# A change to a kernel

A Trainium2 kernel in raw Bass. Each change is traced through the code before it is run; then its result is given, and at the end why.

## The inputs

From the reference program:

~~~python
kernel_name = 'mk_adaln_ffn_d1_seqx_r2_61f93a'
_drawn_inputs = setup_inputs
def setup_inputs(seed: int=0):
    np.random.seed(seed)
    _w = jnp.asarray
    def _rec_inputs():
        import jax
        import jax.numpy as jnp
        _rk = jax.random.key(seed)
        x = -7.109e-05 + 0.9999 * jax.random.normal(jax.random.fold_in(_rk, 1), (8, 512, 2048), jnp.float32)
        _lenS = 512 - jax.random.randint(jax.random.fold_in(_rk, 7), (8,), 0, max(1, 512 // 4) + 1, jnp.int32)
        _lenS2 = 512 - jax.random.randint(jax.random.fold_in(_rk, 8), (8,), 0, max(1, 512 // 4) + 1, jnp.int32)
        itok_B_4_50 = jax.random.randint(jax.random.fold_in(_rk, 11), (8,), 4, 51, jnp.int32)
        return (x, itok_B_4_50)
    x, itok_B_4_50 = _rec_inputs()
    def _L0_cond_setup():
        import jax, jax.numpy as jnp
        import numpy as np
        RANK = 16
        ALPHA = 16.0
        SCALING = ALPHA / RANK
        key = jax.random.key(seed)
        k1, k2, k3, k4 = jax.random.split(key, 4)
        batch, n_tok, d_in, d_out, n_adapters, rank = (8, 1024, 2048, 2048, 64, RANK)
        x = jax.random.normal(k1, (batch, n_tok, d_in), dtype=jnp.float32)
        A = jax.random.normal(k2, (n_adapters, d_out, rank), dtype=jnp.float32) * 0.02
        B = jax.random.normal(k3, (n_adapters, rank, d_in), dtype=jnp.float32)
        adapter_ids = jax.random.randint(k4, (batch,), 0, n_adapters, dtype=jnp.int32)
        return {'x': x, 'A': A, 'B': B, 'adapter_ids': adapter_ids}
    _L0_cond_all = _L0_cond_setup()
    _L0_cond_in = {k: v for k, v in _L0_cond_all.items() if k in ('A', 'B')}
    del _L0_cond_all
    def _L0_ffn_setup():
        import jax, jax.numpy as jnp
        import numpy as np
        BATCH, TOK, DIM, OUT = (4, 1024, 2048, 2048)
        E, R, TOP_K = (8, 16, 2)
        SCALING = 16.0 / R
        key = jax.random.key(seed)
        ks = jax.random.split(key, 6)
        return {'x': jax.random.normal(ks[0], (BATCH, TOK, DIM), dtype=jnp.float32), 'W_base': jax.random.normal(ks[1], (OUT, DIM), dtype=jnp.float32) / np.sqrt(DIM), 'b_base': jax.random.normal(ks[2], (OUT,), dtype=jnp.float32) * 0.01, 'W_gate': jax.random.normal(ks[3], (E, DIM), dtype=jnp.float32) * 0.01, 'A': jax.random.normal(ks[4], (E, R, DIM), dtype=jnp.float32) / np.sqrt(DIM), 'B': jax.random.normal(ks[5], (OUT, OUT // OUT * R * 0 + R), dtype=jnp.float32)[None].repeat(E, 0) * 0.0 + jax.random.normal(ks[5], (E, OUT, R), dtype=jnp.float32) * 0.02}
    _L0_ffn_all = _L0_ffn_setup()
    _L0_ffn_in = {k: v for k, v in _L0_ffn_all.items() if k in ('W_base', 'b_base', 'W_gate', 'A', 'B')}
    del _L0_ffn_all
    return {'x': x, 'itok_B_4_50': itok_B_4_50, 'L0_cond_A': _L0_cond_in['A'], 'L0_cond_B': _L0_cond_in['B'], 'L0_ffn_W_base': _L0_ffn_in['W_base'], 'L0_ffn_b_base': _L0_ffn_in['b_base'], 'L0_ffn_W_gate': _L0_ffn_in['W_gate'], 'L0_ffn_A': _L0_ffn_in['A'], 'L0_ffn_B': _L0_ffn_in['B']}
def setup_inputs(seed=0):
    import zlib
    import numpy as np
    out = dict(_drawn_inputs(seed))
    spreads = {}
    factors = {'L0_ffn_b_base': 8.0}
    for name, (base, spread) in spreads.items():
        noise = np.random.default_rng([zlib.crc32(name.encode()), seed]).standard_normal(out[name].shape)
        drawn = base * np.exp(spread * noise) if base else spread * noise
        out[name] = jnp.asarray(drawn.astype(out[name].dtype))
    for name, factor in factors.items():
        out[name] = (out[name] * factor).astype(out[name].dtype)
    return out
~~~

## The kernel

This version passes the check below.

~~~python
from contextlib import ExitStack
import concourse.bass as bass
from concourse import mybir
F32 = mybir.dt.float32
BF16 = mybir.dt.bfloat16
I32 = mybir.dt.int32
ALU = mybir.AluOpType
ACT = mybir.ActivationFunctionType
AX_X = mybir.AxisListType.X
P = 128
BATCH, TOK, DIM = 8, 512, 2048
RANK = 16
EXPERTS = 8
CH = DIM // P
QUARTERS = 4
QW = DIM // QUARTERS
QC = CH // QUARTERS
STRIPS = 4
SUB = TOK // P
PARTS = 3
HOLD = RANK + EXPERTS
SPREAD = RANK + 2 * EXPERTS
TOP_K = 2
TIE = 2.0 ** -120
EG = EXPERTS * RANK + EXPERTS
QUAD = P // 4
PAIR = 2 * RANK
ROUNDS = BATCH // STRIPS
X_SLOTS = 12
B_SLOTS = 2
Z_SLOTS = 3
WARM_UP = 6
SP_GATHERS, ACT_GATHERS, POOL_GATHERS = (0, 1, 2), (3, 4, 5), (6, 7)
def place(b):
    return 2 * (b % STRIPS) + b // STRIPS
def quarters(b, *which):
    return [(b, q) for q in which]
def chunks(b, first, end):
    return [(b, c) for c in range(first, end)]
STORE_ORDER = (quarters(0, 0, 1, 2) + quarters(1, 0, 1, 2) + quarters(2, 0, 1) + quarters(0, 3) + quarters(1, 3)
               + quarters(2, 2, 3) + [(b, q) for b in range(3, BATCH) for q in range(QUARTERS)])
X_SLOT = {}
X_TURN = {}
for k in range(BATCH * QUARTERS):
    at = divmod(k, QUARTERS)
    X_SLOT[at] = k if k < X_SLOTS else X_SLOT[STORE_ORDER[k - X_SLOTS]]
    X_TURN[at] = 1 if k < X_SLOTS else X_TURN[STORE_ORDER[k - X_SLOTS]] + 1
OUT_ORDER = (chunks(0, 0, 12) + chunks(1, 0, 12) + chunks(2, 0, 8) + chunks(0, 12, 16) + chunks(1, 12, 16)
             + chunks(2, 8, 16) + [(b, c) for b in range(3, BATCH) for c in range(CH)])
OUT_BANK = ([0, 1, 2, 3, 4, 0, 1, 2, 4, 0, 1, 2]
            + [3, 0, 1, 2, 4, 0, 1, 2, 3, 4, 0, 1]
            + [2, 3, 0, 1, 2, 3, 0, 1] + [4, 5, 2, 3] + [0, 1, 4, 5]
            + [4, 5, 0, 1, 2, 3, 4, 5]
            + [0, 1, 2, 3, 4, 5, 0, 1, 2, 3, 4, 5, 0, 1, 2, 3]
            + [4, 5, 0, 1, 4, 5, 0, 1, 2, 3, 4, 5, 0, 1, 2, 3]
            + [(4 + n) % 6 for n in range((BATCH - 5) * CH)])
OUT_NUMBER = {at: n for n, at in enumerate(OUT_ORDER)}
OUT_BEFORE = [max([m for m in range(n) if OUT_BANK[m] == OUT_BANK[n]], default=None) for n in range(BATCH * CH)]
SETS = [(0, 0), (1, 0), (2, 0), (0, 1), (3, 0), (1, 1), (2, 1), (3, 1)]
def adaln_ffn_kernel(nc, xT, ids, A, B, WT, bias, EgT, BeT, fold, spread, block8, rank_desc, ident, out):
    with ExitStack() as ctx:
        def sb(name, shape, dt=F32):
            return ctx.enter_context(nc.sbuf_tensor(name, shape, dt))
        def ps(name):
            return ctx.enter_context(nc.psum_tensor(name, [P, TOK], F32))
        def sem(name):
            return ctx.enter_context(nc.semaphore(name))
        x_sb = sb("x_sb", [P, X_SLOTS, QC, TOK])
        m_sb = sb("m_sb", [P, ROUNDS, QUARTERS, STRIPS, QW])
        w_ring = m_sb[:, 1, :, :, :]
        early = m_sb[:, 0, 2:4, :, :].rearrange("p q s n -> p (q s n)")
        eg_sb = early[:, 0:CH * EG].rearrange("p (c n) -> p c n", c=CH)
        own_at = CH * EG
        ranks_sb = early[:, own_at:own_at + P]
        heads_sb = early[:, own_at + P:own_at + P + BATCH * SPREAD].rearrange("p (b h) -> p b h", b=BATCH)
        ht_at = own_at + P + BATCH * SPREAD
        ht_sb = early[:, ht_at:ht_at + P]
        block8_sb = early[:, ht_at + P:ht_at + 2 * P].rearrange("p (i r) -> p i r", r=RANK)
        desc_at = ht_at + 2 * P
        desc_raw = early[:, desc_at:desc_at + SUB * EXPERTS].rearrange("p (s e) -> p s e", s=SUB)
        lg_at = desc_at + (SUB + 2) * EXPERTS
        spread_sb = early[:, lg_at:lg_at + RANK]
        desc2 = early[:, desc_at + SUB * EXPERTS:desc_at + (SUB + 2) * EXPERTS].rearrange("p (k e) -> p k e", k=2)
        a_raw = m_sb[:, 0, 1, :, :].rearrange("p s n -> p (s n)").rearrange("p (b c r) -> p b c r", b=BATCH, c=CH)
        a_sb = sb("a_sb", [P, CH, BATCH, RANK])
        b_raw = sb("b_raw", [P, B_SLOTS, CH, RANK])
        b_sb = sb("b_sb", [P, B_SLOTS, CH, 2, RANK])
        be_sb = sb("be_sb", [P, DIM])
        g_sb = sb("g_sb", [P, QUARTERS, QW])
        bias_sb = sb("bias_sb", [P, CH])
        ids_sb = sb("ids_sb", [1, BATCH], I32)
        fold_raw = sb("fold_raw", [P, ROUNDS, P], BF16)
        fold_sb = sb("fold_sb", [P, ROUNDS, P])
        mask_sb = sb("mask_sb", [P, 2, RANK])
        hd_sb = sb("hd_sb", [P, BATCH, 2, RANK])
        head_sb = sb("head_sb", [P, BATCH, HOLD])
        desc_sb = sb("desc_sb", [P, STRIPS, EXPERTS])
        ident_sb = sb("ident_sb", [P, P])
        bx_sb = sb("bx_sb", [P, TOK])
        z_sb = sb("z_sb", [P, SUB, EXPERTS, RANK])
        zt_sb = sb("zt_sb", [P, Z_SLOTS, TOK])
        ties = sb("ties", [P, STRIPS, EXPERTS, EXPERTS])
        shift_sb = sb("shift_sb", [P, SUB, EXPERTS])
        exp_sb = sb("exp_sb", [P, SUB, EXPERTS])
        apart = sb("apart", [P, SUB, EXPERTS, EXPERTS])
        goes_first = apart
        ahead = sb("ahead", [P, SUB, EXPERTS, EXPERTS])
        rank_sb = sb("rank_sb", [P, SUB, EXPERTS])
        kept = sb("kept", [P, SUB, EXPERTS])
        route = sb("route", [P, SUB, EXPERTS])
        top = sb("top", [P, SUB])
        total = sb("total", [P, SUB])
        share = sb("share", [P, SUB])
        out_ps = [ps(f"out_ps{i}") for i in range(4)]
        g_ps = [ps(f"g_ps{i}") for i in range(2)]
        bx_ps = ps("bx_ps")
        tok_ps = ps("tok_ps")
        out_bank = out_ps + g_ps
        m_bank = [out_ps] * 4 + [g_ps + [tok_ps, bx_ps]] + [out_ps] * 3
        hl_ps = tok_ps[:, 0:EG]
        h_ps = bx_ps[:, 0:P]
        heads_ps = tok_ps[:, 0:BATCH * SPREAD]
        head_ps = heads_ps.rearrange("p (b h) -> p b h", b=BATCH)
        hold_ps = tok_ps[:, 0:SUB * HOLD].rearrange("p (s h) -> p s h", s=SUB)
        ids_loaded = sem("ids_loaded")
        a_loaded = sem("a_loaded")
        a_pooled = sem("a_pooled")
        be_loaded = sem("be_loaded")
        eg_loaded = sem("eg_loaded")
        consts_loaded = sem("consts_loaded")
        ident_loaded = sem("ident_loaded")
        b_loaded = [sem(f"b_loaded{i}") for i in range(B_SLOTS)]
        b_ready = sem("b_ready")
        a_dve = sem("a_dve")
        a_act = sem("a_act")
        w_loaded = [sem(f"w_loaded{i}") for i in range(QUARTERS)]
        x_loaded = [sem(f"x_loaded{i}") for i in range(X_SLOTS)]
        x_stored = [sem(f"x_stored{i}") for i in range(X_SLOTS)]
        w_used = sem("w_used")
        warm_ready = sem("warm_ready")
        desc_step = sem("desc_step")
        tables_ready = sem("tables_ready")
        own_ready = sem("own_ready")
        hl_done = sem("hl_done")
        ht_ready = sem("ht_ready")
        lg_ready = sem("lg_ready")
        h_done = sem("h_done")
        hd_ready = sem("hd_ready")
        head_done = sem("head_done")
        head_ready = sem("head_ready")
        g_ready = sem("g_ready")
        m_done = sem("m_done")
        m_ready = sem("m_ready")
        bx_done = sem("bx_done")
        bx_ready = sem("bx_ready")
        hold_done = sem("hold_done")
        step = sem("step")
        shifted = sem("shifted")
        exp_ready = sem("exp_ready")
        z_ready = sem("z_ready")
        zt_done = sem("zt_done")
        zt_ready = sem("zt_ready")
        out_done = sem("out_done")
        out_ready = sem("out_ready")
        N_CONSTS = 6
        block = ctx.enter_context(nc.Block())
        def gather_a(eng, b, loaded):
            index = eng.value_load(ids_sb[0:1, b:b + 1], min_val=0, max_val=A.shape[0] - 1)
            p = place(b)
            eng.dma_start(a_raw[:, p:p + 1, :, :], A[bass.ds(index, 1)].rearrange("a p c r -> p a c r")).then_inc(loaded, 16)
        def pack_a(s, copy):
            part = slice(s * QC, (s + 1) * QC)
            return copy(a_sb[:, part, :, :], a_raw[:, :, part, :].rearrange("p b c r -> p c b r"))
        def x_chunk(b, c):
            return x_sb[:, X_SLOT[b, c // QC], c % QC, :]
        @block.sync
        def _(sp):
            sp.dma_start(ids_sb[:, :], ids).then_inc(ids_loaded, 16)
            def load_w(q, s):
                if q > 0:
                    sp.wait_ge(w_used, (q - 1) * QUARTERS + s + 1)
                sp.dma_start(w_ring[:, s, :, :], WT[q, s]).then_inc(w_loaded[s], 16)
            load_w(0, 0)
            sp.wait_ge(ids_loaded, 16)
            for b in SP_GATHERS:
                gather_a(sp, b, a_loaded)
            for s in range(1, QUARTERS):
                load_w(0, s)
            def load_b(b):
                slot = b % B_SLOTS
                index = sp.value_load(ids_sb[0:1, b:b + 1], min_val=0, max_val=B.shape[0] - 1)
                if b >= B_SLOTS:
                    sp.wait_ge(b_ready, b - B_SLOTS + 1)
                sp.dma_start(b_raw[:, slot:slot + 1, :, :], B[bass.ds(index, 1)].rearrange("a p c r -> p a c r")).then_inc(b_loaded[slot], 16)
            def load_x(b, q):
                sp.dma_start(x_sb[:, X_SLOT[b, q], :, :], xT[b, q]).then_inc(x_loaded[X_SLOT[b, q]], 16)
            sp.dma_start(eg_sb, EgT).then_inc(eg_loaded, 16)
            load_w(1, 0)
            sp.dma_start(be_sb[:, :], BeT).then_inc(be_loaded, 16)
            load_w(1, 1)
            load_b(0)
            load_x(0, 0)
            load_w(1, 2)
            load_x(0, 1)
            load_w(1, 3)
            load_x(0, 2)
            load_w(2, 0)
            load_x(0, 3)
            load_w(2, 1)
            load_b(1)
            load_x(1, 0)
            load_w(2, 2)
            load_x(1, 1)
            load_w(2, 3)
            load_x(1, 2)
            load_x(1, 3)
            load_w(3, 0)
            load_b(2)
            load_x(2, 0)
            load_w(3, 1)
            load_x(2, 1)
            load_w(3, 2)
            load_x(2, 2)
            load_w(3, 3)
            load_x(2, 3)
            stores = [0] * X_SLOTS
            def store(b, q, pieces=(QC,)):
                slot = X_SLOT[b, q]
                c = 0
                for n in pieces:
                    sp.wait_ge(out_ready, OUT_NUMBER[b, q * QC + c + n - 1] + 1)
                    sp.dma_start(out[b, q, :, c:c + n, :], x_sb[:, slot, c:c + n, :]).then_inc(x_stored[slot], 16)
                    c += n
                    stores[slot] += 1
            def refill(k):
                slot = X_SLOT[STORE_ORDER[k]]
                b, q = divmod(k + X_SLOTS, QUARTERS)
                sp.wait_ge(x_stored[slot], 16 * X_TURN[STORE_ORDER[k]])
                if q == 0:
                    load_b(b)
                load_x(b, q)
            REFILLS = BATCH * QUARTERS - X_SLOTS
            for k, (b, q) in enumerate(STORE_ORDER):
                if k == BATCH * QUARTERS - 1:
                    store(b, q, (QC // 2,) + (1,) * (QC // 2))
                elif b >= BATCH - 2:
                    store(b, q, (QC // 2,) * 2)
                else:
                    store(b, q)
                if 0 < k <= REFILLS:
                    refill(k - 1)
            for slot in range(X_SLOTS):
                sp.wait_ge(x_stored[slot], 16 * stores[slot])
        @block.gpsimd
        def _(pool):
            pool.wait_ge(ids_loaded, 16)
            for b in POOL_GATHERS:
                gather_a(pool, b, a_pooled)
            pool.wait_ge(consts_loaded, 16 * N_CONSTS)
            pool.tensor_copy(fold_sb[:, :, :], fold_raw[:, :, :]).then_inc(tables_ready, 1)
            for k in range(2):
                pool.tensor_copy(desc2[:, k, :], desc_raw[:, 0, :]).then_inc(desc_step, 1)
            pool.wait_ge(desc_step, 2)
            doubled = desc2.rearrange("p k e -> p (k e)")
            for s in range(STRIPS):
                pool.tensor_copy(desc_sb[:, s, :], doubled[:, EXPERTS - 2 * s:2 * EXPERTS - 2 * s]).then_inc(desc_step, 1)
            for b in range(BATCH):
                slot = b % B_SLOTS
                pool.wait_ge(b_loaded[slot], 16 * (b // B_SLOTS + 1))
                if b >= B_SLOTS:
                    pool.wait_ge(bx_done, b - B_SLOTS + 1)
                pool.tensor_copy(b_sb[:, slot, :, :, :], b_raw[:, slot, :, :].unsqueeze(2).to_broadcast([P, CH, 2, RANK])).then_inc(b_ready, 1)
        @block.scalar
        def _(act):
            act.wait_ge(ids_loaded, 16)
            for b in ACT_GATHERS:
                gather_a(act, b, a_loaded)
            act.dma_start(ident_sb[:, :], ident).then_inc(ident_loaded, 16)
            act.dma_start(bias_sb[:, :], bias).then_inc(consts_loaded, 16)
            act.dma_start(fold_raw[0:PARTS * QUAD, :, :], fold).then_inc(consts_loaded, 16)
            act.dma_start(fold_raw[PARTS * QUAD:P, :, :], fold[0:QUAD]).then_inc(consts_loaded, 16)
            act.dma_start(block8_sb, block8).then_inc(consts_loaded, 16)
            act.dma_start(desc_raw, rank_desc).then_inc(consts_loaded, 16)
            act.dma_start(spread_sb, spread).then_inc(consts_loaded, 16)
            act.wait_ge(a_loaded, 16 * (BATCH - len(POOL_GATHERS)))
            act.wait_ge(a_pooled, 16 * len(POOL_GATHERS))
            for s in (1, 3):
                pack_a(s, lambda o, i: act.activation(o, i, ACT.Copy)).then_inc(a_act, 1)
            def copy_g(q):
                act.wait_ge(w_used, (q + 1) * QUARTERS)
                act.activation(g_sb[:, q, :], g_ps[q % 2][:, :], ACT.Copy).then_inc(g_ready, 1)
            def copy_m(q, g):
                n = SETS.index((q, g))
                act.wait_ge(m_done, n + 1)
                for s in range(STRIPS):
                    act.activation(m_sb[:, g, q, s, :], m_bank[n][s][:, :], ACT.Copy).then_inc(m_ready, 1)
            def copy_bx(b):
                act.wait_ge(bx_done, b + 1)
                if b > 0:
                    act.wait_ge(hold_done, b)
                act.activation(bx_sb[:, :], bx_ps[:, :], ACT.Copy).then_inc(bx_ready, 1)
            def exp(b):
                act.wait_ge(shifted, b + 1)
                act.activation(exp_sb[:, :, :], shift_sb[:, :, :], ACT.Exp).then_inc(exp_ready, 1)
            def copy_zt(b):
                act.wait_ge(zt_done, b + 1)
                act.activation(zt_sb[:, b % Z_SLOTS, :], bx_ps[:, :], ACT.Copy).then_inc(zt_ready, 1)
            copy_g(0)
            copy_m(0, 0)
            copy_g(1)
            copy_m(1, 0)
            copy_bx(0)
            exp(0)
            copy_g(2)
            copy_zt(0)
            copy_bx(1)
            copy_m(2, 0)
            exp(1)
            copy_zt(1)
            copy_bx(2)
            copy_m(0, 1)
            exp(2)
            copy_zt(2)
            copy_g(3)
            copy_m(3, 0)
            copy_bx(3)
            copy_m(1, 1)
            exp(3)
            copy_zt(3)
            copy_bx(4)
            copy_m(2, 1)
            exp(4)
            copy_zt(4)
            copy_bx(5)
            copy_m(3, 1)
            exp(5)
            copy_zt(5)
            for b in range(6, BATCH):
                copy_bx(b)
                exp(b)
                copy_zt(b)
        @block.vector
        def _(dve):
            for t in range(SUB):
                dve.memset(z_sb[:, t, :, :], 0.0).then_inc(warm_ready, 1)
            dve.wait_ge(a_loaded, 16 * (BATCH - len(POOL_GATHERS)))
            dve.wait_ge(a_pooled, 16 * len(POOL_GATHERS))
            for s in (0, 2):
                pack_a(s, dve.tensor_copy).then_inc(a_dve, 1)
            dve.wait_ge(consts_loaded, 16 * N_CONSTS)
            dve.tensor_scalar(ranks_sb.rearrange("p (k r) -> p k r", r=RANK), spread_sb.unsqueeze(1).to_broadcast([P, P // RANK, RANK]),
                              2.0, None, ALU.mult).then_inc(own_ready, 1)
            dve.tensor_tensor(heads_sb[:, :, 0:RANK], spread_sb.unsqueeze(1).to_broadcast([P, BATCH, RANK]), block8_sb, ALU.mult).then_inc(
                own_ready, 1)
            dve.tensor_reduce(mask_sb[:, :, :], block8_sb.rearrange("p (i e) r -> p e r i", e=2), AX_X, ALU.add).then_inc(
                tables_ready, 1)
            pairs = [P, STRIPS, EXPERTS, EXPERTS]
            dve.wait_ge(desc_step, 2 + STRIPS)
            dve.tensor_tensor(goes_first[:, :, :, :], desc_sb[:, :, :].unsqueeze(2).to_broadcast(pairs),
                              desc_sb[:, :, :].unsqueeze(3).to_broadcast(pairs), ALU.is_gt).then_inc(desc_step, 1)
            dve.wait_ge(desc_step, 3 + STRIPS)
            dve.tensor_scalar(ties[:, :, :, :], goes_first[:, :, :, :], -TIE, None, ALU.mult).then_inc(tables_ready, 1)
            dve.wait_ge(hl_done, 1)
            dve.tensor_copy(ht_sb, hl_ps[:, 0:P]).then_inc(ht_ready, 1)
            gates = [P, BATCH, EXPERTS]
            for k in range(2):
                at = RANK + k * EXPERTS
                dve.scalar_tensor_tensor(out=heads_sb[:, :, at:at + EXPERTS], in0=hl_ps[:, P:EG].unsqueeze(1).to_broadcast(gates), scalar=0.5,
                                         in1=block8_sb[:, :, 0:1].to_broadcast(gates), op0=ALU.mult, op1=ALU.mult).then_inc(lg_ready, 1)
            dve.wait_ge(h_done, 1)
            dve.wait_ge(tables_ready, 2)
            dve.tensor_tensor(hd_sb[:, :, :, :],
                              h_ps.rearrange("p (b r) -> p b r", b=BATCH).unsqueeze(2).to_broadcast([P, BATCH, 2, RANK]),
                              mask_sb[:, :, :].unsqueeze(1).to_broadcast([P, BATCH, 2, RANK]), ALU.mult).then_inc(hd_ready, 1)
            dve.wait_ge(head_done, 1)
            dve.tensor_copy(head_sb[:, :, 0:RANK], head_ps[:, :, 0:RANK]).then_inc(head_ready, 1)
            turned = RANK + EXPERTS
            stride = ROUNDS * SPREAD - 2
            by_strip = tok_ps[:, turned:turned + STRIPS * stride].rearrange("p (s k) -> p s k", s=STRIPS)
            head_by_strip = head_sb[:, :, :].rearrange("p (s g) h -> p s g h", g=ROUNDS)
            for g in range(ROUNDS):
                at = g * SPREAD
                dve.tensor_copy(head_by_strip[:, :, g, RANK:HOLD], by_strip[:, :, at:at + EXPERTS]).then_inc(head_ready, 1)
            def wide(x):
                return x.unsqueeze(2).to_broadcast([P, SUB, EXPERTS])
            N_STEPS = 8
            def routing(b):
                count = [0]
                def then(ins):
                    count[0] += 1
                    ins.then_inc(step, 1)
                    dve.wait_ge(step, b * N_STEPS + count[0])
                dve.wait_ge(hold_done, b + 1)
                logits = hold_ps[:, :, RANK:HOLD]
                square = [P, SUB, EXPERTS, EXPERTS]
                then(dve.tensor_reduce(top[:, :], logits, AX_X, ALU.max))
                dve.tensor_tensor(shift_sb[:, :, :], logits, wide(top[:, :]), ALU.subtract).then_inc(shifted, 1)
                dve.wait_ge(shifted, b + 1)
                then(dve.tensor_tensor(apart[:, :, :, :], shift_sb[:, :, :].unsqueeze(2).to_broadcast(square),
                                       shift_sb[:, :, :].unsqueeze(3).to_broadcast(square), ALU.subtract))
                then(dve.tensor_tensor(ahead[:, :, :, :], apart[:, :, :, :],
                                       ties[:, b % STRIPS, :, :].unsqueeze(1).to_broadcast(square), ALU.is_gt))
                then(dve.tensor_reduce(rank_sb[:, :, :], ahead[:, :, :, :], AX_X, ALU.add))
                dve.wait_ge(exp_ready, b + 1)
                then(dve.scalar_tensor_tensor(out=kept[:, :, :], in0=rank_sb[:, :, :], scalar=float(TOP_K), in1=exp_sb[:, :, :],
                                              op0=ALU.is_lt, op1=ALU.mult))
                then(dve.tensor_reduce(total[:, :], kept[:, :, :], AX_X, ALU.add))
                then(dve.reciprocal(share[:, :], total[:, :]))
                then(dve.tensor_tensor(route[:, :, :], kept[:, :, :], wide(share[:, :]), ALU.mult))
                assert count[0] == N_STEPS
                if b > 0:
                    dve.wait_ge(zt_done, b)
                for t in range(SUB):
                    dve.tensor_tensor(z_sb[:, t, :, :],
                                      hold_ps[:, t, 0:RANK].unsqueeze(1).to_broadcast([P, EXPERTS, RANK]),
                                      route[:, t, :].unsqueeze(2).to_broadcast([P, EXPERTS, RANK]), ALU.mult).then_inc(z_ready, 1)
            def finish(b, first, end):
                for c in range(first, end):
                    n = OUT_NUMBER[b, c]
                    dve.wait_ge(out_done, n + 1)
                    x = x_chunk(b, c)
                    dve.scalar_tensor_tensor(out=x, in0=out_bank[OUT_BANK[n]][:, :], scalar=bias_sb[:, c:c + 1], in1=x,
                                             op0=ALU.add, op1=ALU.add).then_inc(out_ready, 1)
            dve.wait_ge(tables_ready, 3)
            routing(0)
            finish(0, 0, 8)
            routing(1)
            finish(0, 8, 12)
            finish(1, 0, 4)
            routing(2)
            finish(1, 4, 12)
            finish(2, 0, 8)
            finish(0, 12, 16)
            finish(1, 12, 16)
            routing(3)
            finish(2, 8, 16)
            for b in range(3, BATCH - 1):
                first = 4 if b < 5 else 5
                finish(b, 0, first)
                routing(b + 1)
                finish(b, first, CH)
            finish(BATCH - 1, 0, CH)
        @block.tensor
        def _(pe):
            pe.wait_ge(warm_ready, SUB)
            warm = z_sb[:, :, :, :].rearrange("p t e r -> p (t e r)")
            for n in range(WARM_UP):
                pe.matmul(out_ps[0][:, :], warm[:, 0:P], warm, start=True, stop=True)
            def multiply_w(q, s):
                if q >= 2 and s == 0:
                    pe.wait_ge(g_ready, q - 1)
                pe.wait_ge(w_loaded[s], 16 * (q + 1))
                if q == 0:
                    pe.wait_ge(a_act if s % 2 else a_dve, s // 2 + 1)
                for i in range(QC):
                    c = s * QC + i
                    mm = pe.matmul(g_ps[q % 2][:, :], a_sb[:, c, :, :].rearrange("p b r -> p (b r)"), w_ring[:, s, i, :], start=(c == 0), stop=(c == CH - 1))
                mm.then_inc(w_used, 1)
            def multiply_m(q, g):
                n = SETS.index((q, g))
                pe.wait_ge(g_ready, q + 1)
                part = slice(q * QW, (q + 1) * QW)
                for s in range(STRIPS):
                    rows = slice(s * QUAD, (s + 1) * QUAD)
                    pe.matmul(m_bank[n][s][:, :], fold_sb[rows, g, :], g_sb[rows, q, :], start=True, stop=False)
                for s in range(STRIPS):
                    for i in range(STRIPS):
                        rows = slice(i * QUAD, (i + 1) * QUAD)
                        j = (i + s) % STRIPS
                        mm = pe.matmul(m_bank[n][s][j * QUAD:(j + 1) * QUAD, :],
                                       hd_sb[rows, ROUNDS * s + g, :, :].rearrange("p e r -> p (e r)"), be_sb[rows, part],
                                       start=False, stop=True)
                mm.then_inc(m_done, 1)
            def multiply_b(b):
                for q in range(QUARTERS):
                    pe.wait_ge(x_loaded[X_SLOT[b, q]], 16 * X_TURN[b, q])
                pe.wait_ge(b_ready, b + 1)
                if b > 0:
                    pe.wait_ge(zt_ready, b)
                for c in range(CH):
                    j = c % STRIPS
                    pair = b_sb[:, b % B_SLOTS, c, :, :].rearrange("p k r -> p (k r)")
                    mm = pe.matmul(bx_ps[QUAD * j:QUAD * (j + 1), :], pair, x_chunk(b, c), start=(c < STRIPS), stop=(c >= CH - STRIPS))
                mm.then_inc(bx_done, 1)
            def multiply_head(b):
                pe.wait_ge(bx_ready, b + 1)
                if b > 0:
                    pe.wait_ge(z_ready, SUB * b)
                for t in range(SUB):
                    mm = pe.matmul(hold_ps[:, t, :], bx_sb[:, t * P:(t + 1) * P], head_sb[:, place(b), :], start=True, stop=True)
                mm.then_inc(hold_done, 1)
            def turn_z(b):
                for t in range(SUB):
                    pe.wait_ge(z_ready, b * SUB + t + 1)
                    mm = pe.transpose(bx_ps[:, t * P:(t + 1) * P], z_sb[:, t, :, :].rearrange("p e r -> p (e r)"), ident_sb[:, :])
                mm.then_inc(zt_done, 1)
            def outputs_left(b, c):
                pe.wait_ge(out_ready, OUT_NUMBER[b, c] + 1)
            def set_copied(q, g, strips=STRIPS):
                pe.wait_ge(m_ready, STRIPS * SETS.index((q, g)) + strips)
            def multiply_out(b, first, end):
                for c in range(first, end):
                    n = OUT_NUMBER[b, c]
                    if c == 0:
                        pe.wait_ge(zt_ready, b + 1)
                    if OUT_BEFORE[n] is not None:
                        pe.wait_ge(out_ready, OUT_BEFORE[n] + 1)
                    pe.matmul(out_bank[OUT_BANK[n]][:, :], m_sb[:, b // STRIPS, c // QC, b % STRIPS, (c % QC) * P:(c % QC + 1) * P],
                              zt_sb[:, b % Z_SLOTS, :], start=True, stop=True).then_inc(out_done, 1)
            def multiply_out_behind(q, g, b, first):
                for k in range(STRIPS):
                    assert OUT_BANK[OUT_NUMBER[b, first + k]] == k
                    set_copied(q, g, k + 1)
                    multiply_out(b, first + k, first + k + 1)
            for s in range(QUARTERS):
                multiply_w(0, s)
            multiply_w(1, 0)
            pe.wait_ge(eg_loaded, 16)
            for c in range(CH):
                mm = pe.matmul(hl_ps, a_sb[:, c, :, :].rearrange("p b r -> p (b r)"), eg_sb[:, c, :], start=(c == 0), stop=(c == CH - 1))
            mm.then_inc(hl_done, 1)
            multiply_w(1, 1)
            pe.wait_ge(ht_ready, 1)
            pe.wait_ge(ident_loaded, 16)
            pe.transpose(h_ps, ht_sb, ident_sb[:, :]).then_inc(h_done, 1)
            pe.wait_ge(own_ready, 2)
            pe.wait_ge(lg_ready, 2)
            pe.matmul(heads_ps, ranks_sb, heads_sb.rearrange("p b h -> p (b h)"), start=True, stop=True).then_inc(head_done, 1)
            multiply_w(1, 2)
            pe.wait_ge(be_loaded, 16)
            pe.wait_ge(hd_ready, 1)
            multiply_m(0, 0)
            multiply_w(1, 3)
            multiply_w(2, 0)
            set_copied(0, 0)
            multiply_m(1, 0)
            multiply_w(2, 1)
            multiply_b(0)
            multiply_w(2, 2)
            pe.wait_ge(head_ready, 1 + ROUNDS)
            multiply_head(0)
            multiply_w(2, 3)
            turn_z(0)
            multiply_w(3, 0)
            set_copied(1, 0)
            multiply_out(0, 0, 4)
            pe.wait_ge(g_ready, 3)
            multiply_out(0, 4, 8)
            multiply_b(1)
            outputs_left(0, 7)
            multiply_m(2, 0)
            multiply_head(1)
            multiply_w(3, 1)
            set_copied(2, 0)
            multiply_out(0, 8, 12)
            turn_z(1)
            multiply_w(3, 2)
            multiply_out(1, 0, 4)
            multiply_b(2)
            outputs_left(1, 3)
            multiply_m(0, 1)
            multiply_head(2)
            multiply_out(1, 4, 5)
            multiply_out_behind(0, 1, 1, 5)
            multiply_out(1, 9, 12)
            turn_z(2)
            multiply_w(3, 3)
            multiply_out(2, 0, 4)
            outputs_left(1, 9)
            pe.wait_ge(z_ready, 3 * SUB)
            pe.wait_ge(zt_ready, 3)
            multiply_m(3, 0)
            multiply_out(2, 4, 8)
            set_copied(3, 0)
            multiply_out(0, 12, 16)
            multiply_out(1, 12, 16)
            multiply_b(3)
            outputs_left(1, 13)
            multiply_m(1, 1)
            multiply_head(3)
            multiply_out(2, 8, 10)
            multiply_out_behind(1, 1, 2, 10)
            turn_z(3)
            multiply_out(2, 14, 16)
            for b in (3, 4):
                multiply_out(b, 0, 4)
                multiply_b(b + 1)
                outputs_left(b, 3)
                multiply_m(b - 1, 1)
                multiply_head(b + 1)
                multiply_out(b, 4, 6)
                multiply_out_behind(b - 1, 1, b, 6)
                multiply_out(b, 10, 13)
                turn_z(b + 1)
                multiply_out(b, 13, 16)
            for b in range(5, BATCH - 1):
                multiply_out(b, 0, 4)
                multiply_b(b + 1)
                multiply_out(b, 4, 5)
                multiply_head(b + 1)
                multiply_out(b, 5, 13)
                turn_z(b + 1)
                multiply_out(b, 13, 16)
            multiply_out(BATCH - 1, 0, CH)
def kernel(x, itok_B_4_50, L0_cond_A, L0_cond_B, L0_ffn_W_base, L0_ffn_b_base, L0_ffn_W_gate, L0_ffn_A, L0_ffn_B):
    import ml_dtypes
    import numpy as np
    import concourse.bacc as bacc
    from concourse.bass_utils import run_bass_kernel_spmd
    def lay(a):
        return np.ascontiguousarray(a)
    x, W = np.asarray(x), np.asarray(L0_ffn_W_base)
    eye, rank_eye = np.eye(P, dtype=np.float32), np.eye(RANK, dtype=np.float32)
    arrays = {
        "xT": lay(x.reshape(BATCH, TOK, QUARTERS, QC, P).transpose(0, 2, 4, 3, 1)),
        "ids": lay(np.asarray(itok_B_4_50).reshape(1, BATCH)),
        "A": lay(np.asarray(L0_cond_A).reshape(-1, P, CH, RANK)),
        "B": lay(np.asarray(L0_cond_B).reshape(-1, RANK, CH, P).transpose(0, 3, 2, 1)),
        "WT": lay(W.reshape(QUARTERS, QW, P, QUARTERS, QC).transpose(0, 3, 2, 4, 1)),
        "bias": lay(np.asarray(L0_ffn_b_base).reshape(CH, P).T),
        "EgT": lay(np.concatenate([np.asarray(L0_ffn_A).reshape(EXPERTS * RANK, P, CH),
                                   np.asarray(L0_ffn_W_gate).reshape(EXPERTS, P, CH)]).transpose(1, 2, 0)),
        "BeT": lay(np.asarray(L0_ffn_B).transpose(0, 2, 1).reshape(EXPERTS * RANK, DIM)),
        "fold": lay(np.tile(np.eye(QUAD, dtype=np.float32).reshape(QUAD, ROUNDS, 1, RANK), (PARTS, 1, EXPERTS, 1)).reshape(
            PARTS * QUAD, ROUNDS, P).astype(ml_dtypes.bfloat16)),
        "spread": lay(np.tile(rank_eye * 0.5, (BATCH, 1))),
        "block8": lay(np.kron(np.eye(EXPERTS, dtype=np.float32), np.ones((RANK, RANK), np.float32)).reshape(P, EXPERTS, RANK)),
        "rank_desc": lay(np.broadcast_to(np.arange(EXPERTS, 0, -1, dtype=np.float32), (P, SUB, EXPERTS))),
        "ident": eye,
    }
    nc = bacc.Bacc("TRN2", target_bir_lowering=False, num_devices=1)
    args = [nc.dram_tensor(name, a.shape, mybir.dt.from_np(a.dtype), kind="ExternalInput").ap()
            for name, a in arrays.items()]
    out = nc.dram_tensor("out", (BATCH, QUARTERS, P, QC, TOK), F32, kind="ExternalOutput").ap()
    adaln_ffn_kernel(nc, *args, out)
    r = run_bass_kernel_spmd(nc, [arrays], core_ids=[0])
    got = r.results[0]["out"].reshape(BATCH, QUARTERS, P, QC, TOK)
    return lay(got.transpose(0, 4, 1, 3, 2).reshape(BATCH, TOK, DIM))
~~~

## The check

Each version is built for the chip and then run in the instruction-level simulator with its race detector on. The run must end, and the outputs must be finite and agree with the reference within bounds. A version can fail by a data race, a semaphore race, a deadlock, NaN or inf, wrong values, a read of memory that it has not written, or a refusal by the build. The simulator fills memory that was never written with NaN and refuses most reads of bytes that still belong to an earlier tile.

## Change 1, to the kernel above

~~~diff
--- before.py
+++ after.py
@@ -29,7 +29,8 @@
 X_SLOTS = 12
 B_SLOTS = 2
 Z_SLOTS = 3
-WARM_UP = 6
+SP_STORES = 4
+WARM_UP = 9
 SP_GATHERS, ACT_GATHERS, POOL_GATHERS = (0, 1, 2), (3, 4, 5), (6, 7)
 def place(b):
     return 2 * (b % STRIPS) + b // STRIPS
@@ -86,6 +87,7 @@
         b_raw = sb("b_raw", [P, B_SLOTS, CH, RANK])
         b_sb = sb("b_sb", [P, B_SLOTS, CH, 2, RANK])
         be_sb = sb("be_sb", [P, DIM])
+        warm_act = sb("warm_act", [P, 1])
         g_sb = sb("g_sb", [P, QUARTERS, QW])
         bias_sb = sb("bias_sb", [P, CH])
         ids_sb = sb("ids_sb", [1, BATCH], I32)
@@ -136,6 +138,7 @@
         w_loaded = [sem(f"w_loaded{i}") for i in range(QUARTERS)]
         x_loaded = [sem(f"x_loaded{i}") for i in range(X_SLOTS)]
         x_stored = [sem(f"x_stored{i}") for i in range(X_SLOTS)]
+        last_stored = sem("last_stored")
         w_used = sem("w_used")
         warm_ready = sem("warm_ready")
         desc_step = sem("desc_step")
@@ -168,8 +171,8 @@
             index = eng.value_load(ids_sb[0:1, b:b + 1], min_val=0, max_val=A.shape[0] - 1)
             p = place(b)
             eng.dma_start(a_raw[:, p:p + 1, :, :], A[bass.ds(index, 1)].rearrange("a p c r -> p a c r")).then_inc(loaded, 16)
-        def pack_a(s, copy):
-            part = slice(s * QC, (s + 1) * QC)
+        def pack_a(first, end, copy):
+            part = slice(first, end)
             return copy(a_sb[:, part, :, :], a_raw[:, :, part, :].rearrange("p b c r -> p c b r"))
         def x_chunk(b, c):
             return x_sb[:, X_SLOT[b, c // QC], c % QC, :]
@@ -184,6 +187,7 @@
             sp.wait_ge(ids_loaded, 16)
             for b in SP_GATHERS:
                 gather_a(sp, b, a_loaded)
+            sp.wait_ge(a_loaded, 16 * 2)
             for s in range(1, QUARTERS):
                 load_w(0, s)
             def load_b(b):
@@ -223,15 +227,6 @@
             load_x(2, 2)
             load_w(3, 3)
             load_x(2, 3)
-            stores = [0] * X_SLOTS
-            def store(b, q, pieces=(QC,)):
-                slot = X_SLOT[b, q]
-                c = 0
-                for n in pieces:
-                    sp.wait_ge(out_ready, OUT_NUMBER[b, q * QC + c + n - 1] + 1)
-                    sp.dma_start(out[b, q, :, c:c + n, :], x_sb[:, slot, c:c + n, :]).then_inc(x_stored[slot], 16)
-                    c += n
-                    stores[slot] += 1
             def refill(k):
                 slot = X_SLOT[STORE_ORDER[k]]
                 b, q = divmod(k + X_SLOTS, QUARTERS)
@@ -240,17 +235,18 @@
                     load_b(b)
                 load_x(b, q)
             REFILLS = BATCH * QUARTERS - X_SLOTS
-            for k, (b, q) in enumerate(STORE_ORDER):
-                if k == BATCH * QUARTERS - 1:
-                    store(b, q, (QC // 2,) + (1,) * (QC // 2))
-                elif b >= BATCH - 2:
-                    store(b, q, (QC // 2,) * 2)
-                else:
-                    store(b, q)
-                if 0 < k <= REFILLS:
-                    refill(k - 1)
-            for slot in range(X_SLOTS):
-                sp.wait_ge(x_stored[slot], 16 * stores[slot])
+            for k in range(REFILLS):
+                refill(k)
+            pieces = 0
+            for k, (b, q) in enumerate(STORE_ORDER[-SP_STORES:]):
+                last = k == SP_STORES - 1
+                c = 0
+                for n in (QC // 2,) + (1,) * (QC // 2) if last else (QC // 2,) * 2:
+                    sp.wait_ge(out_ready, OUT_NUMBER[b, q * QC + c + n - 1] + 1)
+                    sp.dma_start(out[b, q, :, c:c + n, :], x_sb[:, X_SLOT[b, q], c:c + n, :]).then_inc(last_stored, 16)
+                    c += n
+                    pieces += 1
+            sp.wait_ge(last_stored, 16 * pieces)
         @block.gpsimd
         def _(pool):
             pool.wait_ge(ids_loaded, 16)
@@ -264,28 +260,42 @@
             doubled = desc2.rearrange("p k e -> p (k e)")
             for s in range(STRIPS):
                 pool.tensor_copy(desc_sb[:, s, :], doubled[:, EXPERTS - 2 * s:2 * EXPERTS - 2 * s]).then_inc(desc_step, 1)
-            for b in range(BATCH):
+            def double_b(b):
                 slot = b % B_SLOTS
                 pool.wait_ge(b_loaded[slot], 16 * (b // B_SLOTS + 1))
                 if b >= B_SLOTS:
                     pool.wait_ge(bx_done, b - B_SLOTS + 1)
                 pool.tensor_copy(b_sb[:, slot, :, :, :], b_raw[:, slot, :, :].unsqueeze(2).to_broadcast([P, CH, 2, RANK])).then_inc(b_ready, 1)
+            for b in range(B_SLOTS + 1):
+                double_b(b)
+            stores = [0] * X_SLOTS
+            for k, (b, q) in enumerate(STORE_ORDER[:-SP_STORES]):
+                if k % QUARTERS == 0 and B_SLOTS < k // QUARTERS + 2 < BATCH:
+                    double_b(k // QUARTERS + 2)
+                slot = X_SLOT[b, q]
+                pool.wait_ge(out_ready, OUT_NUMBER[b, (q + 1) * QC - 1] + 1)
+                pool.dma_start(out[b, q], x_sb[:, slot, :, :]).then_inc(x_stored[slot], 16)
+                stores[slot] += 1
+            for slot in range(X_SLOTS):
+                pool.wait_ge(x_stored[slot], 16 * stores[slot])
         @block.scalar
         def _(act):
             act.wait_ge(ids_loaded, 16)
             for b in ACT_GATHERS:
                 gather_a(act, b, a_loaded)
-            act.dma_start(ident_sb[:, :], ident).then_inc(ident_loaded, 16)
-            act.dma_start(bias_sb[:, :], bias).then_inc(consts_loaded, 16)
-            act.dma_start(fold_raw[0:PARTS * QUAD, :, :], fold).then_inc(consts_loaded, 16)
-            act.dma_start(fold_raw[PARTS * QUAD:P, :, :], fold[0:QUAD]).then_inc(consts_loaded, 16)
-            act.dma_start(block8_sb, block8).then_inc(consts_loaded, 16)
-            act.dma_start(desc_raw, rank_desc).then_inc(consts_loaded, 16)
-            act.dma_start(spread_sb, spread).then_inc(consts_loaded, 16)
+            act.wait_ge(warm_ready, 1)
+            act.activation(warm_act[:, :], z_sb[:, 0, 0, 0:1], ACT.Copy)
             act.wait_ge(a_loaded, 16 * (BATCH - len(POOL_GATHERS)))
             act.wait_ge(a_pooled, 16 * len(POOL_GATHERS))
             for s in (1, 3):
-                pack_a(s, lambda o, i: act.activation(o, i, ACT.Copy)).then_inc(a_act, 1)
+                pack_a(s * QC, (s + 1) * QC, lambda o, i: act.activation(o, i, ACT.Copy)).then_inc(a_act, 1)
+            act.dma_start(spread_sb, spread).then_inc(consts_loaded, 16)
+            act.dma_start(block8_sb, block8).then_inc(consts_loaded, 16)
+            act.dma_start(ident_sb[:, :], ident).then_inc(ident_loaded, 16)
+            act.dma_start(desc_raw, rank_desc).then_inc(consts_loaded, 16)
+            act.dma_start(fold_raw[0:PARTS * QUAD, :, :], fold).then_inc(consts_loaded, 16)
+            act.dma_start(fold_raw[PARTS * QUAD:P, :, :], fold[0:QUAD]).then_inc(consts_loaded, 16)
+            act.dma_start(bias_sb[:, :], bias).then_inc(consts_loaded, 16)
             def copy_g(q):
                 act.wait_ge(w_used, (q + 1) * QUARTERS)
                 act.activation(g_sb[:, q, :], g_ps[q % 2][:, :], ACT.Copy).then_inc(g_ready, 1)
@@ -345,8 +355,9 @@
                 dve.memset(z_sb[:, t, :, :], 0.0).then_inc(warm_ready, 1)
             dve.wait_ge(a_loaded, 16 * (BATCH - len(POOL_GATHERS)))
             dve.wait_ge(a_pooled, 16 * len(POOL_GATHERS))
-            for s in (0, 2):
-                pack_a(s, dve.tensor_copy).then_inc(a_dve, 1)
+            pack_a(0, 1, dve.tensor_copy).then_inc(a_dve, 1)
+            pack_a(1, QC, dve.tensor_copy).then_inc(a_dve, 1)
+            pack_a(2 * QC, 3 * QC, dve.tensor_copy).then_inc(a_dve, 1)
             dve.wait_ge(consts_loaded, 16 * N_CONSTS)
             dve.tensor_scalar(ranks_sb.rearrange("p (k r) -> p k r", r=RANK), spread_sb.unsqueeze(1).to_broadcast([P, P // RANK, RANK]),
                               2.0, None, ALU.mult).then_inc(own_ready, 1)
@@ -450,10 +461,14 @@
                 if q >= 2 and s == 0:
                     pe.wait_ge(g_ready, q - 1)
                 pe.wait_ge(w_loaded[s], 16 * (q + 1))
-                if q == 0:
-                    pe.wait_ge(a_act if s % 2 else a_dve, s // 2 + 1)
+                if q == 0 and s % 2:
+                    pe.wait_ge(a_act, s // 2 + 1)
+                elif q == 0:
+                    pe.wait_ge(a_dve, 3 if s else 1)
                 for i in range(QC):
                     c = s * QC + i
+                    if q == 0 and c == 1:
+                        pe.wait_ge(a_dve, 2)
                     mm = pe.matmul(g_ps[q % 2][:, :], a_sb[:, c, :, :].rearrange("p b r -> p (b r)"), w_ring[:, s, i, :], start=(c == 0), stop=(c == CH - 1))
                 mm.then_inc(w_used, 1)
             def multiply_m(q, g):
~~~

### Trace

1. The hunks in order.
- Constants: adds `SP_STORES = 4`; `WARM_UP` goes from 6 to 9.
- Buffer `warm_act` [P, 1] and semaphore `last_stored` are added.
- `pack_a` takes chunk bounds instead of a strip number.
- SP gains `sp.wait_ge(a_loaded, 16 * 2)` after its three gathers.
- SP loses most stores, keeping the refills and the last four stores, counted on `last_stored`.
- Pool takes 28 stores on `x_stored[slot]`, interleaved with `double_b`.
- ACT gains a warm-up activation, and its constant DMAs move behind the two packs.
- DVE packs in three pieces: chunk 0, chunks 1-3, chunks 8-11. The PE waits on `a_dve` follow at 1, 2 and 3.

2. Space. Bytes per partition: x_sb 98304, m_sb 65536, a_sb 8192, b_raw 2048, b_sb 4096, be_sb 8192, g_sb 8192, bias 64, ids 32, fold_raw 512, fold_sb 1024, mask 128, hd 1024, head 768, desc 128, ident 512, bx 2048, z 2048, zt 6144, ties 1024, shift and exp 256, apart and ahead 2048, rank, kept and route 384, top, total and share 48. The sum is 212752. Rounding each of the last three to 32 gives 212800. `warm_act` makes it 212832 at most, against about 208 KiB. By this count it just fits; any reserved space not visible here is a small residual risk.

3. Packing. Does PE read a chunk before it is packed? c=0 waits `a_dve` 1 and c=1 waits 2, which covers chunks 1-3. Strip 2 waits 3, which covers 8-11. Strips 1 and 3 wait `a_act` 1 and 2, which cover 4-7 and 12-15. All 16 chunks are covered, and the hl matmuls come later on PE. Closed.

4. ACT warm-up. `act.activation(warm_act[:, :], z_sb[:, 0, 0, 0:1], ACT.Copy)` reads what `dve.memset(z_sb[:, 0...])` wrote, and `act.wait_ge(warm_ready, 1)` waits for that first memset. Is the later DVE write of z_sb ordered behind this read? `routing(0)` waits `hold_done` 1. PE reaches that only after `bx_ready` 1, which `copy_bx(0)` raises later on ACT, a strict FIFO queue. Closed. PE warm-up only reads z_sb and writes `out_ps[0]`; nine passes instead of six change no data.

5. Constants. The increments on `consts_loaded` come from spread, block8, desc, two folds and bias: six, which is `N_CONSTS`. Could the delay form a cycle? ACT needs `a_loaded` 96 and `a_pooled` 32. The gathers need only ids, and Pool issues its own before waiting on the constants. SP's `load_b(2)` needs `b_ready` 1, so it needs the constants, and those do not need SP beyond its gathers. No cycle. The destinations lie in `m_sb[:, 0, 2:4]`, apart from `a_raw` in `m_sb[:, 0, 1]`.

6. Pool stores against refills, first trips. `double_b(0..2)` run first; `double_b(2)` needs `bx_done` 1 and no store. At k=0 Pool stores (0,0) after `out_ready` 12 slots on its own chunk count. SP `refill(0)` waits `x_stored` 16 and issues `load_b(3)` (which needs `b_ready` 2) and x (3,0). At k=4 Pool runs `double_b(3)`, which needs that load and `bx_done` 2. Stores 0-3 are issued already, so `refill(0)` can run. PE `multiply_b(3)` needs refills 0-3, hence stores (0,0), (0,1), (0,2), (1,0), whose outputs precede it on PE. Correction to the k=0 wait: it is `OUT_NUMBER[0, 3] + 1` = 4, not 12.

7. Middle and last trips.
- k=8: `double_b(4)` uses `refill(4)` and `bx_done` 3. `multiply_b(4)` needs stores 4-7, batches 1 and 2, finished earlier.
- k=12: `double_b(5)` needs `refill(8)` and `bx_done` 4.
- k=16: `double_b(6)` needs `refill(12)`; stores 12-15 are batch 3, finished before `multiply_b(6)`.
- k=20: `double_b(7)` needs `refill(16)` and `load_b(7)` with `b_ready` 6, given at k=12 by `double_b(5)`.
- k=24 gives 8, which is not below BATCH.

Eight doublings in all, and no cycle.

8. `x_stored` counts. Each slot has one store in flight: its next store needs a reload, and that reload follows SP's wait on the previous store. The last four stores, batch 7, use `last_stored`: 2+2+2+3 = 9 pieces, and only the total 144 is waited for. Pool waits the total for its own 28. No intermediate value on these semaphores is ambiguous. Store data is ordered by `out_ready`, incremented in order on DVE. `out[b, q]` and `x_sb[:, slot, :, :]` are both [P, 4, 512] F32 with no cast, legal from Pool.

9. The SP throttle. `gather_a(sp, b, a_loaded)` runs for b = 0, 1, 2, each adding 16. ACT runs `gather_a(act, b, a_loaded)` for b = 3, 4, 5 on the same semaphore, each adding 16. Nothing orders these six DMAs among themselves; both engines start when `ids_loaded` reaches 16. Then `sp.wait_ge(a_loaded, 16 * 2)` asks for 32 out of a possible 96. Which increments meet it? Gathers 0 and 1 can, or 3 and 4, or 0 and 5, or parts of all six. The Trainium skill's DMA page says each DMA's +16 arrives as separate engine completions, that completion is not FIFO per issuing engine, and that two in-flight DMAs sharing one semaphore can fill each other's count. The value 32 therefore names no particular pair.

10. Does any data depend on that wait? The lines behind it, `load_w(0, s)` for s = 1..3, write `w_ring` strips not written before and do not read `a_raw`. The readers of `a_raw` wait for 96 and 32, the full totals. So no bytes are at risk, and no hang follows: SP's own gathers supply 48. The values would be right. The check, however, counts as a fault a wait that different increments can meet, and this is exactly that shape. ACT's increments are also unordered with SP's wait.

11. Is such a wait already present elsewhere? `consts_loaded` is waited only at its total 96. `tables_ready` 2 looks similar: Pool's fold increment precedes Pool's `desc_step` increments, and DVE has waited `desc_step` 6, so fold is ordered first and mask second. `w_loaded[s]`, `b_loaded[slot]` and `x_loaded[slot]` have one DMA in flight. The new wait is the only partial wait that different increments can meet.

12. Weighing. Space, packing, stores, refills and doubling all close. What stands is `sp.wait_ge(a_loaded, 16 * 2)`, ambiguous on every schedule and met very early in the run. A detector that judges semaphores apart from data would report it first; one that looks only at the data behind a wait would let the kernel pass with correct results. The forecast is a semaphore race on `a_loaded`.

Verdict before the run: it fails with a semaphore race (chance of passing: 27 in 100).

### Result

The version failed with a semaphore race.

~~~text
SemaphoreRace: SP (I-98) waits for semaphore $101 a_loaded >= 32, which can be met by Activation (I-462) (incremented it to 16), SP (I-68) (incremented it to 32) and also by Activation (I-490) (incremented it to 80), SP (I-96) (incremented it to 96): on hardware the wait may pass after either.
~~~

## Trying a fix

Step 9 found this fault: `sp.wait_ge(a_loaded, 16 * 2)` is the wait at 32 on semaphore $101. Activation's 16 and SP's 32 can meet it, as can Activation's 80 and SP's 96. SP's first two gathers need a semaphore of their own, waited only at its total.

~~~diff
--- before.py
+++ after.py
@@ -127,4 +127,5 @@
         ids_loaded = sem("ids_loaded")
         a_loaded = sem("a_loaded")
+        a_first = sem("a_first")
         a_pooled = sem("a_pooled")
         be_loaded = sem("be_loaded")
@@ -187,6 +188,6 @@
             sp.wait_ge(ids_loaded, 16)
             for b in SP_GATHERS:
-                gather_a(sp, b, a_loaded)
-            sp.wait_ge(a_loaded, 16 * 2)
+                gather_a(sp, b, a_first if b < 2 else a_loaded)
+            sp.wait_ge(a_first, 16 * 2)
             for s in range(1, QUARTERS):
                 load_w(0, s)
@@ -286,5 +287,6 @@
             act.wait_ge(warm_ready, 1)
             act.activation(warm_act[:, :], z_sb[:, 0, 0, 0:1], ACT.Copy)
-            act.wait_ge(a_loaded, 16 * (BATCH - len(POOL_GATHERS)))
+            act.wait_ge(a_first, 16 * 2)
+            act.wait_ge(a_loaded, 16 * (BATCH - 2 - len(POOL_GATHERS)))
             act.wait_ge(a_pooled, 16 * len(POOL_GATHERS))
             for s in (1, 3):
@@ -354,5 +356,6 @@
             for t in range(SUB):
                 dve.memset(z_sb[:, t, :, :], 0.0).then_inc(warm_ready, 1)
-            dve.wait_ge(a_loaded, 16 * (BATCH - len(POOL_GATHERS)))
+            dve.wait_ge(a_first, 16 * 2)
+            dve.wait_ge(a_loaded, 16 * (BATCH - 2 - len(POOL_GATHERS)))
             dve.wait_ge(a_pooled, 16 * len(POOL_GATHERS))
             pack_a(0, 1, dve.tensor_copy).then_inc(a_dve, 1)
~~~

Gathers 0 and 1 alone raise `a_first`, to exactly 32. Gathers 2 to 5 raise `a_loaded` to 64, and `a_pooled` stays at 32. Every wait on the three now asks for a full total, and both packing engines still cover all eight gathers. One semaphore is added and no SBUF. The remaining risk is a fault later in the run, in the moved stores or constants, whose counts recount cleanly. Chance of passing: 89 in 100.

The patched version passed the check.

The run confirms that the split ends the race and that no later fault was hidden behind it; the patched version was not run on a chip. It cures the fault and keeps the throttle, now tied to SP's gathers 0 and 1. That gives up release by whichever of the six gathers' increments first reach 32. A semaphore for all three SP gathers, waited at 48, would remove the ambiguity too, but SP would then also wait for gather 2.

## Why change 1 failed

The rule comes from the race detector: an increment that a wait does not count, but that can help fill the count in place of a counted one, is safe only when it is ordered after the wait or after the increments that the wait counted. The gathers of SP and ACT had neither order. Before the change `a_loaded` was waited only at its full total, so no increment was left over.

On a chip the old wait guards no bytes: it only delays what SP issues behind it, first `load_w(0, s)` for s = 1 to 3, which write fresh `w_ring` strips, and the `a_raw` readers wait for full totals. The code therefore says only the checker objects; the failing version on a chip is not run.

The trace in hindsight. Step 9 decided it, and step 10 rightly found that no data depends on the wait.

Step 5 is false in "The destinations lie in `m_sb[:, 0, 2:4]`": only `block8_sb`, `desc_raw` and `spread_sb` do; `fold_raw` (two DMAs), `bias_sb` and `ident_sb` are separate buffers.

Step 11 is false in "so fold is ordered first and mask second": DVE issues the mask reduce before it waits for `desc_step` 6, so those two are unordered. Both precede `ties`, so `tables_ready` 2 still means fold plus mask.

The pass of the patched version, which keeps the Pool stores, `double_b` order, split packing and `warm_act`, settles the doubts of steps 2 to 8 for the check, including whether the buffers of step 2 fit; it does not confirm any spare bytes.

To carry over. When a change adds a wait below the total of a semaphore, look at each increment that the wait does not count, whether from another engine or from the waiting engine's own DMAs. If one can help fill the count in place of a counted one and is ordered neither after the wait nor after the increments that the wait counts, different increments can meet the wait, even where it only paces and no data depends on it.
